# Two mixture-of-experts layers around rotary multi-head self-attention, with residuals

A Trainium2 kernel in raw Bass, and a series of changes to it. Each change is traced through the code, then its result is given.

The kernel normalises tokens in chunks of 512, routes each to experts through DRAM slots, runs the experts, then does query, key and value projection, attention, and a second routed expert stage. Each stage gives every engine its own instruction list, and explicit semaphores order producers and consumers across engines. Most buffers come in pairs indexed by `q` or in rings, so a chunk or head is prepared while the one before it is consumed. In `attention` the tensor engine computes the products for the row maxima one head and `LEAD` tiles ahead of the scores; the vector engine reduces them, gpsimd splits the maxima into three bf16 parts, and the transposed parts return as extra operand rows. The rows `ek[q][QROWS:MROWS, :]`, the buffers `vh[q]` and the tile `mp` are initialised once, with `inited` reporting the end.

## The inputs

The reference program's inputs, by name, type and shape:

~~~text
L0_attn_x: float32 [2, 2048, 256]
L0_attn_sin: float32 [1369, 16]
L0_attn_cos: float32 [1369, 16]
L0_attn_w_qkv: float32 [256, 768]
L0_attn_b_qkv: float32 [768]
L0_attn_w_proj: float32 [256, 256]
L0_attn_b_proj: float32 [256]
L0_ffn_w_router: float32 [256, 8]
L0_ffn_b_router: float32 [8]
L0_ffn_w1: float32 [8, 256, 1024]
L0_ffn_b1: float32 [8, 1024]
L0_ffn_w2: float32 [8, 1024, 256]
L0_ffn_b2: float32 [8, 256]
~~~

## The kernel

This version passes the check below. Parts that the changes do not touch are left out, as marked.

~~~python
from contextlib import ExitStack
import concourse.bass as bass
from concourse import mybir
F32, F32R, BF16, I32 = mybir.dt.float32, mybir.dt.float32r, mybir.dt.bfloat16, mybir.dt.int32
ALU = mybir.AluOpType
ACT = mybir.ActivationFunctionType
AX = mybir.AxisListType
P = 128
B, T, D = 2, 2048, 256
N = B * T
KD = D // P
H, DH = 16, 16
HALF = DH // 2
N_ROPE = 1369
PREFIX = T - N_ROPE
NE, FF = 8, 1024
KF = FF // P
CAP = int(1.25 * N / NE)
SLOT_TILES = CAP // P
TILES = N // P
CHUNK = 512
CT = CHUNK // P
NCH = N // CHUNK
BCH = T // CHUNK
ROW = D + 2
SLOTS = NE * CAP
EPS = 1e-5
NH = B * H
KT = T // P
PARTS = 3
SPLIT = 6
QROWS = SPLIT * DH
MROWS = QROWS + PARTS
LEAD = 4
FT = 4
HT = P // DH
HH = CAP // 2
def wait(eng, sem, value):
    if not isinstance(value, int) or value > 0:
        eng.wait_ge(sem, value)
def hold(eng, sem, value, passed):
    if not isinstance(value, int) or value > 0:
        eng.wait_ge(sem, value)
        eng.sem_inc(passed, 1)
class Norm:
    pass
class Steps:
    def __init__(self, eng, sem):
        self.eng, self.sem, self.base, self.n = eng, sem, 0, 0
    def add(self, ins):
        ins.then_inc(self.sem, 1)
        self.n += 1
    def settle(self):
        self.eng.wait_ge(self.sem, self.base + self.n)
    def settle_alone(self, passed):
        hold(self.eng, self.sem, self.base + self.n, passed)
    def restart(self, base):
        self.base, self.n = base, 0
def pair_loop(eng, steps, head, body, pairs):
    head()
    at = steps.n if steps else 0
    body(0, False)
    per = steps.n - at if steps else 0
    with eng.Fori(1, pairs - 1) as i:
        if steps:
            steps.restart(i * per + at)
        body(i, False)
    if steps:
        steps.restart((pairs - 1) * per + at)
    body(pairs - 1, True)
def build(nc, x, sin, cos, w_qkv, b_qkv, w_proj, b_proj, w_router, b_router, w1, b1, w2, b2, out):
    ctx = ExitStack()
    def sem(name):
        return ctx.enter_context(nc.semaphore(name))
    def pair(name):
        return [sem(f"{name}{q}") for q in range(2)]
    def sb(scope, name, shape, dt=F32):
        return scope.enter_context(nc.sbuf_tensor(name, shape, dt))
    def ps(scope, name, shape, dt=F32):
        return scope.enter_context(nc.psum_tensor(name, shape, dt))
    slots = nc.dram_tensor("slots", [SLOTS + 2 * N, ROW], F32).ap()
    resid = [nc.dram_tensor("resid0", [N + CAP, D], F32).ap(), out]
    qk_parts = nc.dram_tensor("qk_parts", [B * FT * PARTS * P, T], BF16).ap()
    max_rows = nc.dram_tensor("max_rows", [2, P, PARTS * 32], BF16).ap()
    attn = nc.dram_tensor("attn", [NH * 32, T], F32).ap()
    rden = nc.dram_tensor("rden", [NH, T], F32).ap()
    with ctx:
# ... lines 88 to 119 left out
        CONSTS = 3
# ... lines 121 to 176 left out
        def prepare(scope):
# ... lines 178 to 183 left out
            SMALL = 4 + 2 * FT
            prep = Prepare()
            def sync(sp):
# ... lines 187 to 190 left out
                for f in range(FT):
                    for s in range(2):
                        src = b_qkv[0, f * P:(f + 1) * P].rearrange("(h s d) -> s h d", h=HT, s=2)[s]
                        sp.dma_start(bqk[s * 64:(s + 1) * 64, f:f + 1], src).then_inc(small_loaded, 16)
                sp.wait_ge(tab_set, 1)
                t0, p0 = PREFIX // P, PREFIX % P
                for n, src in enumerate((cos, sin)):
                    sp.dma_start(tab[p0:P, n, t0, :], src[0:P - p0, :]).then_inc(tab_loaded, 16)
                    sp.dma_start(tab[:, n, t0 + 1:KT, :],
                                 src[P - p0:N_ROPE, :].rearrange("(t p) d -> p t d", p=P)).then_inc(tab_loaded, 16)
            def gpsimd(pool):
                nc.gpsimd.memset(tab[:, 0], 1.0)
# ... lines 203 to 244 left out
        def norm_buffers(scope, tag, XR):
            nb = Norm()
            nb.x = XR
            nb.st = [sb(scope, f"st{tag}{q}", [P, CT, 6]) for q in range(2)]
            nb.mv = [sb(scope, f"mv{tag}{q}", [P, CT, 2]) for q in range(2)]
            nb.ve = [sb(scope, f"ve{tag}{q}", [P, CT]) for q in range(2)]
            nb.rs = [sb(scope, f"rs{tag}{q}", [P, CT]) for q in range(2)]
            nb.xn = [sb(scope, f"xn{tag}{q}", [P, CT, D]) for q in range(2)]
            nb.xT = [sb(scope, f"xT{tag}{q}", [P, KD, CHUNK]) for q in range(2)]
            nb.pT = ps(scope, f"pT{tag}", [P, KD, CHUNK])
            nb.stats, nb.ve_made, nb.rstd = sem(f"stats{tag}"), sem(f"ve_made{tag}"), sem(f"rstd{tag}")
            nb.normed, nb.turned, nb.xT_ready = sem(f"normed{tag}"), sem(f"turned{tag}"), sem(f"xT_ready{tag}")
            return nb
        def norm_stats(nb, steps, c, q):
# ... lines 259 to 261 left out
            steps.settle_alone(passed[0])
            for j in range(CT):
                ins = nc.vector.bn_aggr(nb.mv[q][:, j, :], nb.st[q][:, j, :])
            ins.then_inc(nb.stats, 1)
        def norm_rstd(pool, nb, c, q):
            hold(pool, nb.stats, c + 1, passed[1])
            nc.gpsimd.tensor_scalar(nb.ve[q][:], nb.mv[q][:, :, 1], EPS, None, ALU.add).then_inc(nb.ve_made, 1)
            pool.wait_ge(nb.ve_made, c + 1)
            nc.gpsimd.tensor_tensor(out=nb.rs[q][:], in0=nb.ve[q][:], in1=mhalf[:], op=ALU.pow).then_inc(nb.rstd, 1)
        def norm_apply(dve, nb, c, q):
            wait(dve, nb.turned, c - 1)
            dve.wait_ge(nb.stats, c + 1)
            dve.wait_ge(nb.rstd, c + 1)
            for j in range(CT):
                ins = nc.vector.tensor_scalar(nb.xn[q][:, j, :], nb.x[:, bass.ds(c * CT + j, 1), :].rearrange("p a d -> p (a d)"),
                                              nb.mv[q][:, j, 0:1], nb.rs[q][:, j:j + 1], ALU.subtract, ALU.mult)
            ins.then_inc(nb.normed, 1)
        def norm_turn(pe, nb, c, q):
            pe.wait_ge(nb.normed, c + 1)
            wait(pe, nb.xT_ready, c)
            for k in range(KD):
                for j in range(CT):
                    ins = nc.tensor.transpose(nb.pT[:, k, j * P:(j + 1) * P], nb.xn[q][:, j, k * P:(k + 1) * P], ident[:])
            ins.then_inc(nb.turned, 1)
        def norm_evacuate(act, nb, c, q):
            act.wait_ge(nb.turned, c + 1)
            nc.scalar.activation(nb.xT[q][:], nb.pT[:], ACT.Copy).then_inc(nb.xT_ready, 1)
        def bank_pair(scope, name):
            banks = ps(scope, name, [P, 2, CHUNK])
            return [banks[:, q, 0:CT * NE].rearrange("p (j e) -> p j e", j=CT) for q in range(2)]
        def route(m, project, XR, start=None):
            tag = f"r{m}"
            with ExitStack() as scope:
                nb = norm_buffers(scope, tag, XR)
# ... lines 296 to 337 left out
                def _(sp):
                    if not project:
                        def load(c, q, n):
                            wait(sp, x_loaded[q], 16 * n)
                            sp.dma_start(XR[:, bass.ds(c * CT, CT), :],
                                         x[bass.ds(c * CHUNK, CHUNK), :].rearrange("(t p) d -> p t d", p=P)).then_inc(x_loaded[q], 16)
                        load(0, 0, 0)
                        load(1, 1, 0)
# ... lines 346 to 367 left out
                    def store(c):
                        sp.wait_ge(x_ready, c + 1)
                        sp.dma_start(resid[m][bass.ds(c * CHUNK, CHUNK), :].rearrange("(t p) d -> p t d", p=P),
                                     XR[:, bass.ds(c * CT, CT), :]).then_inc(x_stored, 16)
                        hold(sp, x_stored, 16 * (c + 1), passed[2])
# ... lines 373 to 388 left out
                def _(pe):
# ... lines 390 to 405 left out
                    def prefix(c, q):
# ... lines 407 to 411 left out
                        nc.tensor.matmul(pP[q], ones[:], seen_b[q][:].unsqueeze(1).to_broadcast([P, CT, NE]),
                                         start=False, stop=True).then_inc(prefixed, 1)
                    def head():
                        if project:
                            attend(0, 0)
                            attend(1, 1)
                        else:
                            start.tensor(pe)
                        norm_turn(pe, nb, 0, 0)
                        score(0, 0)
                    def body(i, last):
                        for q in range(2):
                            c = 2 * i + q
                            if project and not last:
                                attend(c + 2, q)
                            if not (last and q):
                                norm_turn(pe, nb, c + 1, 1 - q)
                            prefix(c, q)
                            if not (last and q):
                                score(c + 1, 1 - q)
                    pair_loop(pe, None, head, body, NCH // 2)
                @block.scalar
                def _(act):
                    def evacuate(c, q):
                        wait(act, logits, c - 1)
                        norm_evacuate(act, nb, c, q)
                    def body(i, last):
                        for q in range(2):
                            c = 2 * i + q
                            if not (last and q):
                                evacuate(c + 1, 1 - q)
                            act.wait_ge(less_made, c + 1)
                            nc.scalar.activation(ex[q][:], less[q][:], ACT.Exp).then_inc(exped, 1)
                            act.wait_ge(nb.normed, c + 1)
                            wait(act, scattered[q], 128 * i)
                            nc.scalar.activation(rows[q][:, :, :, 0:D], nb.xn[q][:].unsqueeze(1).to_broadcast([P, 2, CT, D]),
                                                 ACT.Copy).then_inc(row_copied, 1)
                    def head():
                        if not project:
                            start.scalar(act)
                        evacuate(0, 0)
                    pair_loop(act, None, head, body, NCH // 2)
                @block.gpsimd
                def _(pool):
                    def scatter(c, q):
                        pool.wait_ge(routed, c + 1)
                        hold(pool, row_copied, c + 1, passed[1])
                        for k in range(2):
                            for j in range(CT):
                                nc.gpsimd.indirect_dma_start(
                                    out=slots, out_offset=bass.IndirectOffsetOnAxis(ap=dest[q][:, k, j:j + 1], axis=0),
                                    in_=rows[q][:, k, j, :], in_offset=None).then_inc(scattered[q], 16)
                    def body(i, last):
                        for q in range(2):
                            if not last:
                                norm_rstd(pool, nb, 2 * i + q + 2, q)
                            scatter(2 * i + q, q)
                    def head():
                        if not project:
                            start.gpsimd(pool)
                        norm_rstd(pool, nb, 0, 0)
                        norm_rstd(pool, nb, 1, 1)
                        pool.wait_ge(slots_ready, 16 * NE * (m + 1))
                    pair_loop(pool, None, head, body, NCH // 2)
                    for q in range(2):
                        pool.wait_ge(scattered[q], 128 * (NCH // 2))
                    pool.wait_ge(spare_ready, 32)
                @block.vector
                def _(dve):
                    steps = Steps(dve, steps_sem)
                    def divide(c, q, n):
                        dve.wait_ge(o_loaded[q], 64 * (n + 1))
                        wait(dve, projected, c - 1)
                        nc.vector.tensor_tensor(out=onT[q][:], in0=num[q][:], in1=rcp[q][:], op=ALU.mult).then_inc(o_made, 1)
                    def residual(c, q, n):
                        if not project:
# ... lines 488 to 497 left out
                    def choose(c, q):
# ... lines 499 to 519 left out
                        nc.vector.tensor_tensor(out=less[q][:, :, NE], in0=top[q][:, 1, :], in1=top[q][:, 0, :],
                                                op=ALU.subtract).then_inc(less_made, 1)
                    def place(c, q, n):
                        dve.wait_ge(prefixed, c + 1)
# ... lines 524 to 552 left out
                        steps.settle()
                        nc.vector.tensor_copy(rows[q][:].bitcast(I32)[:, :, :, D + 1],
                                              tok_id[:, bass.ds(c * CT, CT)].unsqueeze(1).to_broadcast([P, 2, CT]))
                        nc.vector.tensor_tensor(out=rows[q][:, :, :, D], in0=gate[:],
                                                in1=gsum[:, 1, :].unsqueeze(1).to_broadcast([P, 2, CT]),
                                                op=ALU.mult).then_inc(routed, 1)
                    def normalise(c, q):
                        wait(dve, row_copied, c - 1)
                        norm_apply(dve, nb, c, q)
                    def head():
                        steps.add(nc.vector.memset(seen[0][:], 0.0))
                        steps.add(nc.vector.memset(seen_b[0][:], 0.0))
                        if project:
                            divide(0, 0, 0)
                            divide(1, 1, 0)
                        for c in range(2):
                            residual(c, c, 0)
                            norm_stats(nb, steps, c, c)
                        normalise(0, 0)
                        if not project:
                            dve.wait_ge(consts, CONSTS)
                            dve.wait_ge(start.first_loaded, 48)
                    def body(i, last):
                        for q in range(2):
                            c = 2 * i + q
                            if project and not last:
                                divide(c + 2, q, i + 1)
                            if not (last and q):
                                normalise(c + 1, 1 - q)
                            choose(c, q)
                            if not last:
                                residual(c + 2, q, i + 1)
                                norm_stats(nb, steps, c + 2, q)
                            place(c, q, i)
                            if project and isinstance(i, int) and c == 0:
                                dve.wait_ge(den_loaded, 16)
                                nc.vector.reciprocal(den[:], den[:]).then_inc(den_inv, 1)
                    pair_loop(dve, steps, head, body, NCH // 2)
        def experts(m):
            tag = f"e{m}"
            with ExitStack() as scope:
                prep = prepare(scope) if m == 0 else None
                XE = [sb(scope, f"XE{tag}{q}", [P, SLOT_TILES, ROW]) for q in range(2)]
                XT = [sb(scope, f"XT{tag}{p}", [P, KD, CAP], F32R) for p in ("hi", "lo")]
# ... lines 597 to 599 left out
                HRING = 2
                hf = [sb(scope, f"hf{tag}{r}", [P, CAP]) for r in range(HRING)]
                PASSES = ((0, 0), (0, 1), (1, 0))
                b1c = [sb(scope, f"b1c{tag}{q}", [P, KF]) for q in range(2)]
                Y = [sb(scope, f"Y{tag}{q}", [P, SLOT_TILES, D]) for q in range(2)]
# ... lines 605 to 617 left out
                GROUPS = [(0, 2), (2, 4), (4, 5)]
                NG = len(GROUPS)
                @block.sync
                def _(sp):
                    def load_slots(e, q):
                        sp.dma_start(XE[q][:], slots[bass.ds(e * CAP, CAP), :].rearrange("(j p) d -> p j d", p=P)).then_inc(x_in[q], 16)
                    for q in range(2):
                        load_slots(q, q)
                    if prep:
                        prep.sync(sp)
                    def body(i):
                        for q in range(2):
                            e = 2 * i + q + 2
                            sp.wait_ge(added, 16 * SLOT_TILES * (e - 1))
                            load_slots(e, q)
                            sp.wait_ge(o_out, SLOT_TILES * (e - 1))
                            load_weights(sp, e, q)
# ... lines 635 to 675 left out
                    def body(i, last):
                        for q in range(2):
                            e = 2 * i + q
                            up(e)
                            if not (last and q):
                                turn(e + 1, 1 - q, i + q, 0, 2)
                            down(e, q, 0, 1)
                            if not (last and q):
                                turn(e + 1, 1 - q, i + q, 2, NG)
                            down(e, q, 1, SLOT_TILES)
# ... lines 686 to 695 left out
                    def body(i, last):
                        for q in range(2):
                            e = 2 * i + q
                            nc.scalar.activation(b1c[q][:], b1T[:, bass.ds(e * KF, KF)], ACT.Copy).then_inc(bias_in, 1)
                            act.wait_ge(bias_in, e + 1)
                            for f in range(KF):
                                act.wait_ge(h_made, KF * e + f + 1)
                                wait(act, h_out, KF * e + f - HRING + 1)
                                nc.scalar.activation(hf[f % HRING][:].rearrange("p (h c) -> p h c", h=2), pH[:, f % 2, :, 0:HH],
                                                     ACT.Gelu, bias=b1c[q][:, f:f + 1]).then_inc(g_made, 1)
                                if f == 1:
                                    wait(act, o_made, SLOT_TILES * e)
                                    nc.scalar.activation(W2s[0][:], W2[q][:], ACT.Copy).then_inc(w2_hi, 1)
                            if not (last and q):
                                high1(e + 1, 1 - q, i + q)
# ... lines 711 to 715 left out
                    def evacuate(e, q):
                        for g, (a, b) in enumerate(GROUPS):
                            dve.wait_ge(x_turned, NG * e + g + 1)
                            wait(dve, h_made, KF * e)
                            src = pX[:, (NG * q + g) % 2, :, 0:(b - a) * P]
                            high = XT[0][:, :, a * P:b * P]
                            nc.vector.tensor_copy(high, src).then_inc(xt_hi, 1)
                            dve.wait_ge(xt_hi, NG * e + g + 1)
                            nc.vector.tensor_tensor(out=XT[1][:, :, a * P:b * P], in0=src, in1=high, op=ALU.subtract).then_inc(x_out, 1)
# ... lines 725 to 742 left out
                    def head():
                        low1(0, 0)
                        evacuate(0, 0)
                    def body(i, last):
                        for q in range(2):
                            e = 2 * i + q
                            for f in range(KF):
                                hidden(e, f)
                            if not (last and q):
                                evacuate(e + 1, 1 - q)
                            wait(dve, added, 16 * SLOT_TILES * (e - 1))
                            for j in range(SLOT_TILES):
                                result(e, q, j)
                                if j == 0 and not (last and q):
                                    low1(e + 1, 1 - q)
# ... lines 758 to 761 left out
                def _(pool):
# ... lines 763 to 765 left out
                    def low2(e, q):
                        pool.wait_ge(w2_hi, e + 1)
                        nc.gpsimd.tensor_tensor(out=W2s[1][:], in0=W2[q][:], in1=W2s[0][:], op=ALU.subtract).then_inc(w2_lo, 1)
                    def body(i, last):
                        for q in range(2):
                            e = 2 * i + q
                            low2(e, q)
                            wait(pool, added, 16 * SLOT_TILES * e)
                            for j in range(SLOT_TILES):
                                hold(pool, y_made, SLOT_TILES * e + j + 1, passed[1])
                                nc.gpsimd.indirect_dma_start(
                                    out=resid[m], out_offset=bass.IndirectOffsetOnAxis(ap=XE[q][:].bitcast(I32)[:, j, D + 1:D + 2], axis=0),
                                    in_=Y[q][:, j, :], in_offset=None, compute_op=ALU.add).then_inc(added, 16)
                    pair_loop(pool, None, lambda: None, body, NE // 2)
                    pool.wait_ge(added, 16 * SLOT_TILES * NE)
        def load_parts(sp, n, dq, dk, sm):
            for s in range(2):
                at = 0
                for part, copies in ((0, 3), (1, 2), (2, 1)):
# ... lines 785 to 788 left out
                    ks = view[(1, s) + at_head + (slice(0, copies),)].rearrange("b g h a d t -> (b g h) a d t")
                    sp.dma_start(dq[rows, :], qs.unsqueeze(0).to_broadcast([copies, HALF, T])).then_inc(sm, 16)
                    sp.dma_start(dk[rows, :], ks[0]).then_inc(sm, 16)
                    at += copies
        def qkv(VA, XR, mq0, mk0, m_loaded):
            with ExitStack() as scope:
                nb = norm_buffers(scope, "q", XR)
                RING = 4
                LAG = 2
# ... lines 798 to 811 left out
                ITEMS = 2 * FT
                @block.sync
                def _(sp):
                    def load(c, q, n):
                        wait(sp, x_loaded[q], 16 * n)
                        sp.dma_start(XR[:, bass.ds(c * CT, CT), :],
                                     resid[0][bass.ds(c * CHUNK, CHUNK), :].rearrange("(t p) d -> p t d", p=P)).then_inc(x_loaded[q], 16)
                    for q in range(2):
                        load(q, q, 0)
                    with sp.Fori(1, NCH // 2) as i:
                        for q in range(2):
                            load(2 * i + q, q, i)
                    def store(i, k0, k1):
                        for k in range(k0, k1):
                            q, f = divmod(k, FT)
                            sp.wait_ge(low, ITEMS * i + k + 1)
                            sp.wait_ge(mid, ITEMS * i + k + 1)
                            b, qc = i // 2, 2 * (i % 2) + q
                            base = (b * FT + f) * PARTS * P
                            dst = qk_parts[bass.ds(base, PARTS * P), bass.ds(qc * CHUNK, CHUNK)].rearrange("(a p) t -> p a t", a=PARTS)
                            sp.dma_start(dst, spl[k % RING][:]).then_inc(stored[k % RING], 16)
                    with sp.Fori(0, NCH // 2 - 1) as i:
                        store(i, 0, ITEMS)
                    for r in range(RING):
                        sp.wait_ge(stored[r], 16 * (ITEMS // RING) * (NCH // 2 - 1))
                    load_parts(sp, 0, mq0, mk0, m_loaded[0])
                    store(NCH // 2 - 1, 0, ITEMS)
                    for r in range(RING):
                        sp.wait_ge(stored[r], 16 * (ITEMS // RING) * (NCH // 2))
                @block.tensor
                def _(pe):
                    def turn(c, q):
                        norm_turn(pe, nb, c, q)
                    def body(i, last):
                        for q in range(2):
                            c = 2 * i + q
                            pe.wait_ge(nb.xT_ready, c + 1)
                            for f in range(FT):
                                if f == 3 and not (last and q):
                                    turn(c + 1, 1 - q)
                                wait(pe, q_read, FT * c + f - 1)
                                for k in range(KD):
                                    ins = nc.tensor.matmul(pQ[:, f % 2, :], wqk[:, k, f * P:(f + 1) * P], nb.xT[q][:, k, :],
                                                           start=(k == 0), stop=(k == KD - 1))
                                ins.then_inc(q_made, 1)
                                if f not in (1, 2):
                                    continue
                                g = f - 1
                                wait(pe, v_out, 2 * c + g - 1)
                                for j in range(2):
                                    for k in range(KD):
                                        t = 2 * g + j
                                        ins = nc.tensor.matmul(pV[:, g, j, :], nb.xT[q][:, k, t * P:(t + 1) * P], wv[:, k, :],
                                                               start=(k == 0), stop=(k == KD - 1))
                                ins.then_inc(v_made, 1)
                    pair_loop(pe, None, lambda: turn(0, 0), body, NCH // 2)
                @block.scalar
                def _(act):
                    def evacuate(c, q):
                        wait(act, q_made, FT * (c - 1))
                        norm_evacuate(act, nb, c, q)
                    def high(n, r, uses):
# ... lines 874 to 876 left out
                    def middle(n, r):
                        act.wait_ge(rem_made, n + 1)
                        nc.scalar.activation(spl[r][:, 1, :], rem[r][:], ACT.Copy).then_inc(mid, 1)
                    def body(i, last):
                        for k in range(ITEMS):
                            n = ITEMS * i + k
                            if k % FT == 3 and not (last and k >= FT):
                                evacuate(2 * i + k // FT + 1, 1 - k // FT)
                            high(n, k % RING, 2 * i + k // RING)
                            if not (isinstance(i, int) and i == 0 and k < LAG):
                                middle(n - LAG, (k - LAG) % RING)
                    pair_loop(act, None, lambda: evacuate(0, 0), body, NCH // 2)
                    total = ITEMS * (NCH // 2)
                    for n in range(total - LAG, total):
                        middle(n, n % RING)
                @block.gpsimd
                def _(pool):
                    def add(n, k):
                        pool.wait_ge(q_read, n + 1)
                        wait(pool, rem_made, n - RING + 1)
                        nc.gpsimd.tensor_tensor(out=tr[k % RING][:], in0=ta[k % 2][:], in1=tb[k % 2][:], op=ALU.add).then_inc(summed, 1)
                    def lowest(n, r):
                        pool.wait_ge(mid, n + 1)
                        nc.gpsimd.tensor_tensor(out=spl[r][:, 2, :], in0=rem[r][:], in1=spl[r][:, 1, :], op=ALU.subtract).then_inc(low, 1)
                    def body(i, last):
                        for k in range(ITEMS):
                            n = ITEMS * i + k
                            if k % FT == 0 and not (last and k >= FT):
                                norm_rstd(pool, nb, 2 * i + k // FT + 1, 1 - k // FT)
                            add(n, k)
                            if not (isinstance(i, int) and i == 0 and k < LAG + 1):
                                lowest(n - LAG - 1, (k - LAG - 1) % RING)
                    pair_loop(pool, None, lambda: norm_rstd(pool, nb, 0, 0), body, NCH // 2)
                    total = ITEMS * (NCH // 2)
                    for n in range(total - LAG - 1, total):
                        lowest(n, n % RING)
                    pool.wait_ge(nb.normed, NCH)
                    pool.wait_ge(low, total)
                @block.vector
                def _(dve):
                    steps = Steps(dve, steps_sem)
                    def stats(c, q, n):
                        hold(dve, x_loaded[q], 16 * (n + 1), passed[0])
                        norm_stats(nb, steps, c, q)
                    def rope(n, k, qc):
                        f = k % FT
                        dve.wait_ge(q_made, n + 1)
# ... lines 924 to 933 left out
                    def remainder(n, r):
                        dve.wait_ge(hi, n + 1)
                        wait(dve, low, n - RING + 1)
                        nc.vector.tensor_tensor(out=rem[r][:], in0=tr[r][:], in1=spl[r][:, 0, :], op=ALU.subtract).then_inc(rem_made, 1)
                    def head():
                        stats(0, 0, 0)
                        stats(1, 1, 0)
                        norm_apply(dve, nb, 0, 0)
                    def body(i, last):
                        for k in range(ITEMS):
                            n = ITEMS * i + k
                            q, f = divmod(k, FT)
                            c = 2 * i + q
                            more = not (last and q)
                            if f == 3 and not last:
                                stats(c + 2, q, i + 1)
                            rope(n, k, 2 * (i % 2) + q)
                            if f == 1 and more:
                                norm_apply(dve, nb, c + 1, 1 - q)
                            if not (isinstance(i, int) and i == 0 and k < LAG):
                                remainder(n - LAG, (k - LAG) % RING)
                            if f in (1, 2):
                                g = f - 1
                                dve.wait_ge(v_made, 2 * c + g + 1)
                                nc.vector.tensor_tensor(out=VA[:, bass.ds(c * CT + 2 * g, 2), :], in0=pV[:, g],
                                                        in1=bv[:].unsqueeze(1).to_broadcast([P, 2, D]), op=ALU.add).then_inc(v_out, 1)
                    pair_loop(dve, steps, head, body, NCH // 2)
                    total = ITEMS * (NCH // 2)
                    for n in range(total - LAG, total):
                        remainder(n, n % RING)
                    dve.wait_ge(v_out, 2 * NCH)
        def attention(VA, XR, mq0, mk0, m_loaded):
            with ExitStack() as scope:
# ... lines 967 to 970 left out
                RING = 4
# ... lines 972 to 981 left out
                MB = 3
# ... lines 983 to 994 left out
                HALFS = 2 * KT
                MS = 4 * KT
                def maxima_of(n, u):
                    return (n + 1, u + LEAD) if u + LEAD < KT else (n + 2, u + LEAD - KT)
                def exists(h):
                    return not isinstance(h, int) or h < NH
                def run(eng, body, steps=None):
                    body(-1, 1)
                    if steps:
# ... lines 1004 to 1018 left out
                def _(sp):
# ... lines 1020 to 1027 left out
                    def body(n, q):
# ... lines 1029 to 1048 left out
                        if exists(n + 1):
                            max_to_rows(n + 1, 1 - q)
                            if exists(n + 3):
                                sp.wait_ge(m_reduced, MS * (n + 2))
                                load_parts(sp, n + 3, mq[1 - q], mk[1 - q], m_loaded[1 - q])
                    def store(h, q):
                        sp.wait_ge(o_out, h + 1)
                        sp.dma_start(attn[bass.ds(h * 32, 32), :].rearrange("r (j t) -> j r t", j=4), oe[q][:]).then_inc(o_stored[q], 16)
                    run(sp, body)
                    store(NH - 1, 1)
# ... lines 1059 to 1062 left out
                def _(pe):
                    def maxima(h, t, q, j0, j1):
                        if t == 0 and j0 == 0:
                            pe.wait_ge(m_loaded[q], 192 * ((h - q) // 2 + 1 if isinstance(h, int) else h // 2 + 1))
                        for j in range(j0, j1):
                            s = 4 * t + j
                            wait(pe, m_reduced, MS * h + (s - MB + 1 if s else 0))
                            nc.tensor.matmul(pM[:, s % MB, :], mq[q][:, t * P:(t + 1) * P], mk[q][:, j * CHUNK:(j + 1) * CHUNK],
                                             start=True, stop=True).then_inc(m_scored, 1)
                    def scores(n, u, g, q):
                        wait(pe, exped, HALFS * n + 2 * u + g - 1)
                        for j in range(2):
                            ins = nc.tensor.matmul(pS[:, g, j, :], ek[q][:, u * P:(u + 1) * P],
                                                   eq[q][:, (2 * g + j) * CHUNK:(2 * g + j + 1) * CHUNK], start=True, stop=True)
                        ins.then_inc(scored, 1)
# ... lines 1078 to 1080 left out
                            pe.wait_ge(v_ready, n + 1)
                            wait(pe, o_out, n)
                        for j in range(4):
                            ins = nc.tensor.matmul(pO[32 * j:32 * (j + 1), :], vh[q][:, u, :], pt[u % RING][:, j * CHUNK:(j + 1) * CHUNK],
                                                   start=(u == 0), stop=(u == KT - 1))
                        ins.then_inc(summed, 1)
                    for t in range(LEAD):
                        maxima(0, t, 0, 0, 4)
                    def body(n, q):
                        real = not (isinstance(n, int) and n < 0)
                        for u in range(KT):
                            h, t = maxima_of(n, u)
                            mqq = 1 - q if t >= LEAD else q
                            if real:
                                if u == 0:
                                    half = n // 2
                                    if isinstance(n, int) and n == 0:
                                        pe.wait_ge(inited, 1)
                                    pe.wait_ge(e_loaded[q], 192 * (half + 1))
                                    pe.wait_ge(m_rows[q], 48 * (half + 1))
                                scores(n, u, 0, q)
                            if exists(h):
                                maxima(h, t, mqq, 0, 2)
                            if real:
                                scores(n, u, 1, q)
                            if exists(h):
                                maxima(h, t, mqq, 2, 3)
                            if real and u:
                                values(n, u - 1, q)
                            elif real and not (isinstance(n, int) and n == 0):
                                values(n - 1, KT - 1, 1 - q)
                            if exists(h):
                                maxima(h, t, mqq, 3, 4)
# ... lines 1114 to 1116 left out
                def _(act):
                    def evacuate(h, q, uses):
                        act.wait_ge(summed, KT * (h + 1))
                        wait(act, o_stored[q], 16 * uses)
                        nc.scalar.activation(oe[q][:], pO[:], ACT.Copy).then_inc(o_out, 1)
                    def body(n, q):
                        if isinstance(n, int) and n < 0:
                            return
                        for u in range(KT):
                            wait(act, summed, KT * n + u - RING + 1)
                            for g in range(2):
                                act.wait_ge(scored, HALFS * n + 2 * u + g + 1)
                                nc.scalar.activation(pt[u % RING][:, g * 1024:(g + 1) * 1024], pS[:, g], ACT.Exp,
                                                     scale=DH ** -0.5).then_inc(exped, 1)
                            if u == 0 and not (isinstance(n, int) and n == 0):
                                evacuate(n - 1, 1 - q, (n - 1) // 2)
# ... lines 1133 to 1135 left out
                def _(dve):
                    def reduce(h, t, q):
                        for j in range(4):
                            s = 4 * t + j
                            dve.wait_ge(m_scored, MS * h + s + 1)
                            nc.vector.tensor_reduce(out=mx4[q][:, t, j:j + 1], in_=pM[:, s % MB, :], axis=AX.X,
                                                    op=ALU.max).then_inc(m_reduced, 1)
                    for t in range(LEAD):
                        reduce(0, t, 0)
                    def body(n, q):
                        for u in range(KT):
                            h, t = maxima_of(n, u)
                            if exists(h):
                                reduce(h, t, 1 - q if t >= LEAD else q)
                                if t == KT - 1:
                                    dve.wait_ge(m_reduced, MS * (h + 1))
                                    wait(dve, m_parted, h)
                                    nc.vector.tensor_reduce(out=mx[:], in_=mx4[1 - q][:], axis=AX.X, op=ALU.max).then_inc(m_done, 1)
                            if u == KT - 3 and exists(n + 1):
                                dve.wait_ge(m_parted, n + 2)
                                wait(dve, max_stored, 16 * (n + 1))
                                nc.vector.transpose(mt[:], mp[:]).then_inc(m_turned, 1)
                        if isinstance(n, int) and n == NH - 3:
                            dve.wait_ge(den_loaded, 16)
                            nc.vector.reciprocal(den[:], den[:]).then_inc(den_inv, 1)
                    run(dve, body)
                @block.gpsimd
                def _(pool):
                    steps = Steps(pool, pool_steps)
                    def split_maxima(h):
# ... lines 1166 to 1169 left out
                            steps.settle_alone(passed[1])
                            steps.add(nc.gpsimd.tensor_copy(mp[:, a, 0:KT], ma[:, a]))
                            steps.settle()
                            steps.add(nc.gpsimd.tensor_tensor(out=ma[:, a + 1], in0=ma[:, a], in1=mp[:, a, 0:KT], op=ALU.subtract))
                        steps.settle_alone(passed[1])
                        nc.gpsimd.tensor_copy(mp[:, 2, 0:KT], ma[:, 2]).then_inc(m_parted, 1)
                    for q in range(2):
                        steps.add(nc.gpsimd.memset(ek[q][QROWS:MROWS, :], 1.0))
                        steps.settle()
                        steps.add(nc.gpsimd.memset(vh[q][:], 1.0))
                        steps.settle()
                    nc.gpsimd.memset(mp[:], 0.0).then_inc(inited, 1)
                    pool.wait_ge(inited, 1)
                    def body(n, q):
                        if exists(n + 1):
                            hold(pool, summed, KT * n, passed[1])
                            b = (n + 1) // H
                            h0 = ((n + 1) % H) * DH
                            src = VA[:, bass.ds(b * KT, KT), bass.ds(h0, DH)]
                            nc.gpsimd.tensor_copy(vh[1 - q][:, :, 0:DH], src).then_inc(v_ready, 1)
                            split_maxima(n + 1)
                        if not (isinstance(n, int) and n < 0):
                            xs = XR[:, bass.ds(n, 1), :].rearrange("p a d -> p (a d)")
                            nc.gpsimd.tensor_tensor(out=xs, in0=xs, in1=bp[:], op=ALU.add).then_inc(bias_added, 1)
                    run(pool, body, steps)
                    pool.wait_ge(bias_added, TILES)
        with ExitStack() as scope:
            XR = sb(scope, "XR0", [P, TILES, D])
            route(0, False, XR, setup(scope))
        experts(0)
        with ExitStack() as scope:
            XR = sb(scope, "XR1", [P, TILES, D])
            with ExitStack() as inner:
                VA = sb(inner, "VA", [P, TILES, D])
# ... lines 1204 to 1210 left out
_INS = ["L0_attn_x", "L0_attn_sin", "L0_attn_cos", "L0_attn_w_qkv", "L0_attn_b_qkv", "L0_attn_w_proj", "L0_attn_b_proj",
        "L0_ffn_w_router", "L0_ffn_b_router", "L0_ffn_w1", "L0_ffn_b1", "L0_ffn_w2", "L0_ffn_b2"]
def kernel(**inputs):
# ... lines 1214 to 1220 left out
    for name in _INS:
# ... lines 1222 to 1224 left out
        args.append(nc.dram_tensor(name, a.shape, mybir.dt.from_np(a.dtype), kind="ExternalInput").ap())
    out = nc.dram_tensor("out", (N + CAP, D), F32, kind="ExternalOutput").ap()
# ... lines 1227 to 1230 left out
~~~

## The check

Each version is built for the chip and then run in the instruction-level simulator with its race detector on. The run must end, and the outputs must be finite and agree with the reference within bounds. A version can fail by a data race (a PSUM bank conflict among them), a semaphore race, a deadlock, NaN or inf, wrong values, a read of memory that it has not written, or a refusal by the build. The simulator fills memory that was never written with NaN and refuses most reads of bytes that still belong to an earlier tile.

## Change 1, to the kernel above

~~~diff
--- before.py
+++ after.py
@@ -821,8 +821,8 @@
                     with sp.Fori(1, NCH // 2) as i:
                         for q in range(2):
                             load(2 * i + q, q, i)
-                    def store(i, k0, k1):
-                        for k in range(k0, k1):
+                    with sp.Fori(0, NCH // 2) as i:
+                        for k in range(ITEMS):
                             q, f = divmod(k, FT)
                             sp.wait_ge(low, ITEMS * i + k + 1)
                             sp.wait_ge(mid, ITEMS * i + k + 1)
@@ -830,12 +830,9 @@
                             base = (b * FT + f) * PARTS * P
                             dst = qk_parts[bass.ds(base, PARTS * P), bass.ds(qc * CHUNK, CHUNK)].rearrange("(a p) t -> p a t", a=PARTS)
                             sp.dma_start(dst, spl[k % RING][:]).then_inc(stored[k % RING], 16)
-                    with sp.Fori(0, NCH // 2 - 1) as i:
-                        store(i, 0, ITEMS)
                     for r in range(RING):
                         sp.wait_ge(stored[r], 16 * (ITEMS // RING) * (NCH // 2 - 1))
                     load_parts(sp, 0, mq0, mk0, m_loaded[0])
-                    store(NCH // 2 - 1, 0, ITEMS)
                     for r in range(RING):
                         sp.wait_ge(stored[r], 16 * (ITEMS // RING) * (NCH // 2))
                 @block.tensor
@@ -1094,8 +1091,6 @@
                             if real:
                                 if u == 0:
                                     half = n // 2
-                                    if isinstance(n, int) and n == 0:
-                                        pe.wait_ge(inited, 1)
                                     pe.wait_ge(e_loaded[q], 192 * (half + 1))
                                     pe.wait_ge(m_rows[q], 48 * (half + 1))
                                 scores(n, u, 0, q)
@@ -1140,6 +1135,10 @@
                             dve.wait_ge(m_scored, MS * h + s + 1)
                             nc.vector.tensor_reduce(out=mx4[q][:, t, j:j + 1], in_=pM[:, s % MB, :], axis=AX.X,
                                                     op=ALU.max).then_inc(m_reduced, 1)
+                    for q in range(2):
+                        nc.vector.memset(vh[q][:], 1.0)
+                        nc.vector.memset(ek[q][QROWS:MROWS, :], 1.0)
+                    nc.vector.memset(mp[:], 0.0).then_inc(inited, 1)
                     for t in range(LEAD):
                         reduce(0, t, 0)
                     def body(n, q):
@@ -1173,12 +1172,6 @@
                             steps.add(nc.gpsimd.tensor_tensor(out=ma[:, a + 1], in0=ma[:, a], in1=mp[:, a, 0:KT], op=ALU.subtract))
                         steps.settle_alone(passed[1])
                         nc.gpsimd.tensor_copy(mp[:, 2, 0:KT], ma[:, 2]).then_inc(m_parted, 1)
-                    for q in range(2):
-                        steps.add(nc.gpsimd.memset(ek[q][QROWS:MROWS, :], 1.0))
-                        steps.settle()
-                        steps.add(nc.gpsimd.memset(vh[q][:], 1.0))
-                        steps.settle()
-                    nc.gpsimd.memset(mp[:], 0.0).then_inc(inited, 1)
                     pool.wait_ge(inited, 1)
                     def body(n, q):
                         if exists(n + 1):
~~~

The change folds the last `qk_parts` stores into one loop ahead of `load_parts`, moves the `vh`, `ek` and `mp` memsets to the vector engine, and drops the tensor engine's `inited` wait. Two things are to be checked: whether the `stored[r]` waits before `load_parts` cover every store it reads, and whether `scores` and `values` are still ordered after the memsets of `ek` and `vh`.

The loop makes `NCH // 2` = 4 trips of `ITEMS` = 8 stores, so each `stored[r]` receives eight stores, 128 in all. Head 0 is in batch 0, which trips 0 and 1 write (`b` is `i // 2`). The wait before `load_parts` asks for 16 * 2 * 3 = 96. The Trainium skill's "DMA: Bandwidth & Descriptors" warns that transfers in flight together can fill such a count early. Here a slot's stores do not overlap: each reads `spl[k % RING]` and raises `stored[k % RING]`, which the scalar engine's `high` waits for before refilling the slot, and that refilling, which passes the race detector in the kernel, is untouched. A slot's seventh store follows its sixth's completion, so 96 means that trips 0 to 2 have landed.

The five vector memsets precede `reduce(0, t, 0)`. That queue is strict FIFO, by the skill's "PSUM — Partial Sum Buffer". `maxima` at `s = 3` waits for `m_reduced` at 1, raised behind the memsets, and every `scores` and `values` follows it. gpsimd's `pool.wait_ge(inited, 1)` keeps its copy into `vh` and its split into `mp` behind them too.

Verdict: it passes the check.

Result: the version passed the check.

## Change 2, to the kernel above

~~~diff
--- before.py
+++ after.py
@@ -249,6 +249,8 @@
             nb.mv = [sb(scope, f"mv{tag}{q}", [P, CT, 2]) for q in range(2)]
             nb.ve = [sb(scope, f"ve{tag}{q}", [P, CT]) for q in range(2)]
             nb.rs = [sb(scope, f"rs{tag}{q}", [P, CT]) for q in range(2)]
+            nb.shift = [sb(scope, f"shift{tag}{q}", [P, CT]) for q in range(2)]
+            nb.shifted = sem(f"shifted{tag}")
             nb.xn = [sb(scope, f"xn{tag}{q}", [P, CT, D]) for q in range(2)]
             nb.xT = [sb(scope, f"xT{tag}{q}", [P, KD, CHUNK]) for q in range(2)]
             nb.pT = ps(scope, f"pT{tag}", [P, KD, CHUNK])
@@ -265,16 +267,22 @@
             ins.then_inc(nb.stats, 1)
         def norm_rstd(pool, nb, c, q):
             hold(pool, nb.stats, c + 1, passed[1])
+            hold(pool, nb.normed, c - 1, passed[1])
             nc.gpsimd.tensor_scalar(nb.ve[q][:], nb.mv[q][:, :, 1], EPS, None, ALU.add).then_inc(nb.ve_made, 1)
             pool.wait_ge(nb.ve_made, c + 1)
             nc.gpsimd.tensor_tensor(out=nb.rs[q][:], in0=nb.ve[q][:], in1=mhalf[:], op=ALU.pow).then_inc(nb.rstd, 1)
-        def norm_apply(dve, nb, c, q):
-            wait(dve, nb.turned, c - 1)
+        def norm_shift(dve, nb, c, q):
             dve.wait_ge(nb.stats, c + 1)
             dve.wait_ge(nb.rstd, c + 1)
+            wait(dve, nb.normed, c - 1)
+            nc.vector.scalar_tensor_tensor(out=nb.shift[q][:], in0=nb.mv[q][:, :, 0], scalar=-1.0, in1=nb.rs[q][:],
+                                           op0=ALU.mult, op1=ALU.mult).then_inc(nb.shifted, 1)
+        def norm_apply(act, nb, c, q):
+            wait(act, nb.turned, c - 1)
+            act.wait_ge(nb.shifted, c + 1)
             for j in range(CT):
-                ins = nc.vector.tensor_scalar(nb.xn[q][:, j, :], nb.x[:, bass.ds(c * CT + j, 1), :].rearrange("p a d -> p (a d)"),
-                                              nb.mv[q][:, j, 0:1], nb.rs[q][:, j:j + 1], ALU.subtract, ALU.mult)
+                ins = nc.scalar.activation(nb.xn[q][:, j, :], nb.x[:, bass.ds(c * CT + j, 1), :].rearrange("p a d -> p (a d)"),
+                                           ACT.Identity, bias=nb.shift[q][:, j:j + 1], scale=nb.rs[q][:, j:j + 1])
             ins.then_inc(nb.normed, 1)
         def norm_turn(pe, nb, c, q):
             pe.wait_ge(nb.normed, c + 1)
@@ -439,6 +447,8 @@
                         for q in range(2):
                             c = 2 * i + q
                             if not (last and q):
+                                wait(act, row_copied, c)
+                                norm_apply(act, nb, c + 1, 1 - q)
                                 evacuate(c + 1, 1 - q)
                             act.wait_ge(less_made, c + 1)
                             nc.scalar.activation(ex[q][:], less[q][:], ACT.Exp).then_inc(exped, 1)
@@ -449,6 +459,7 @@
                     def head():
                         if not project:
                             start.scalar(act)
+                        norm_apply(act, nb, 0, 0)
                         evacuate(0, 0)
                     pair_loop(act, None, head, body, NCH // 2)
                 @block.gpsimd
@@ -568,7 +579,7 @@
                         for c in range(2):
                             residual(c, c, 0)
                             norm_stats(nb, steps, c, c)
-                        normalise(0, 0)
+                        norm_shift(dve, nb, 0, 0)
                         if not project:
                             dve.wait_ge(consts, CONSTS)
                             dve.wait_ge(start.first_loaded, 48)
@@ -578,7 +589,7 @@
                             if project and not last:
                                 divide(c + 2, q, i + 1)
                             if not (last and q):
-                                normalise(c + 1, 1 - q)
+                                norm_shift(dve, nb, c + 1, 1 - q)
                             choose(c, q)
                             if not last:
                                 residual(c + 2, q, i + 1)
@@ -883,9 +894,14 @@
                             if k % FT == 3 and not (last and k >= FT):
                                 evacuate(2 * i + k // FT + 1, 1 - k // FT)
                             high(n, k % RING, 2 * i + k // RING)
+                            if k % FT == 1 and not (last and k >= FT):
+                                norm_apply(act, nb, 2 * i + k // FT + 1, 1 - k // FT)
                             if not (isinstance(i, int) and i == 0 and k < LAG):
                                 middle(n - LAG, (k - LAG) % RING)
-                    pair_loop(act, None, lambda: evacuate(0, 0), body, NCH // 2)
+                    def head():
+                        norm_apply(act, nb, 0, 0)
+                        evacuate(0, 0)
+                    pair_loop(act, None, head, body, NCH // 2)
                     total = ITEMS * (NCH // 2)
                     for n in range(total - LAG, total):
                         middle(n, n % RING)
@@ -938,7 +954,7 @@
                     def head():
                         stats(0, 0, 0)
                         stats(1, 1, 0)
-                        norm_apply(dve, nb, 0, 0)
+                        norm_shift(dve, nb, 0, 0)
                     def body(i, last):
                         for k in range(ITEMS):
                             n = ITEMS * i + k
@@ -948,8 +964,8 @@
                             if f == 3 and not last:
                                 stats(c + 2, q, i + 1)
                             rope(n, k, 2 * (i % 2) + q)
-                            if f == 1 and more:
-                                norm_apply(dve, nb, c + 1, 1 - q)
+                            if f == 0 and more:
+                                norm_shift(dve, nb, c + 1, 1 - q)
                             if not (isinstance(i, int) and i == 0 and k < LAG):
                                 remainder(n - LAG, (k - LAG) % RING)
                             if f in (1, 2):
@@ -1151,7 +1167,7 @@
                                     dve.wait_ge(m_reduced, MS * (h + 1))
                                     wait(dve, m_parted, h)
                                     nc.vector.tensor_reduce(out=mx[:], in_=mx4[1 - q][:], axis=AX.X, op=ALU.max).then_inc(m_done, 1)
-                            if u == KT - 3 and exists(n + 1):
+                            if u == KT - LEAD and exists(n + 1):
                                 dve.wait_ge(m_parted, n + 2)
                                 wait(dve, max_stored, 16 * (n + 1))
                                 nc.vector.transpose(mt[:], mp[:]).then_inc(m_turned, 1)
~~~

The change moves `norm_apply` to the scalar engine, fed by a new vector-engine `norm_shift`, and issues the `mt` transpose at `u == KT - LEAD`. Two things are to be checked: whether `rs`, `shift` and `xn` are rewritten only after their last readers finish, and whether the new waits on `shifted`, `normed` and `row_copied` form no cycle across the engines in `route` and `qkv`.

`norm_rstd` for chunk c rewrites `rs[q]`, last used for chunk c - 2. Its hold asks `normed` for c - 1, raised by that chunk's last activation, on a strict FIFO queue and after its `shifted`. `norm_shift` asks the same count before rewriting `shift[q]`. `norm_apply` asks `turned` for c - 1, so the transposes have read `xn[q]`. In `route`, `wait(act, row_copied, c)` ahead of chunk c + 1 covers the copy of chunk c - 1. Every rewrite follows its last reader.

In `route`, the vector engine issues `norm_shift` for c + 1 before `choose(c, q)`. The scalar engine applies it before waiting on `less_made`, and `row_copied` at c is its own earlier increment. gpsimd's new hold for c + 1 asks for chunk c - 1. In `qkv`, the shift follows item 0, the apply follows `high` of item 1, and the tensor engine asks for the result at `f == 3`, after issuing the `f = 1` matmuls. All waits point backwards.

With `LEAD` 4, `m_done` comes at `u` = 11, ahead of the transpose at 12. The split that the transpose awaits holds on `summed` at 16n, raised at `u` = 0 of the tensor engine's body, so it needs none of the reductions now behind the transpose.

Verdict: it passes the check.

Result: the version passed the check.

## Change 3, to the kernel above

~~~diff
--- before.py
+++ after.py
@@ -31,7 +31,8 @@
 SPLIT = 6
 QROWS = SPLIT * DH
 MROWS = QROWS + PARTS
-LEAD = 4
+LEAD = 5
+EARLY = 4
 FT = 4
 HT = P // DH
 HH = CAP // 2
@@ -286,6 +287,14 @@
         def norm_evacuate(act, nb, c, q):
             act.wait_ge(nb.turned, c + 1)
             nc.scalar.activation(nb.xT[q][:], nb.pT[:], ACT.Copy).then_inc(nb.xT_ready, 1)
+        def load_sums(sp, i, q, num, rcp, o_loaded):
+            b, qc = i // 2, 2 * (i % 2) + q
+            for k in range(KD):
+                h0 = b * H + k * HT
+                src = attn[bass.ds(h0 * 32, HT * 32), bass.ds(qc * CHUNK, CHUNK)]
+                sp.dma_start(num[q][:, k], src.rearrange("(h r) t -> h r t", r=32)[:, 0:DH, :]).then_inc(o_loaded[q], 16)
+                src = rden[bass.ds(h0, HT), bass.ds(qc * CHUNK, CHUNK)]
+                sp.dma_start(rcp[q][:, k], src.unsqueeze(1).to_broadcast([HT, DH, CHUNK])).then_inc(o_loaded[q], 16)
         def bank_pair(scope, name):
             banks = ps(scope, name, [P, 2, CHUNK])
             return [banks[:, q, 0:CT * NE].rearrange("p (j e) -> p j e", j=CT) for q in range(2)]
~~~

The change raises `LEAD` from 4 to 5, so that `maxima` runs one tile further ahead, and adds a constant `EARLY` and a helper `load_sums`. Two things are to be checked: whether `mq`, `mk` and `mx4` hold the right head when `maxima_of` crosses to the next one, and whether the vector engine issues `m_done` before its `m_parted` wait at `u == KT - 3`.

With `LEAD` 5, both engines first run tiles 0 to 4 of head 0. In `body(n, q)`, `maxima_of` gives tiles 5 to 15 of head n + 1 at `u` = 0 to 10, then tiles 0 to 4 of head n + 2. The test `t >= LEAD` is true exactly for head n + 1, so both engines use index `1 - q` for it and `q` for head n + 2. `mq[1 - q]` and `mk[1 - q]` are refilled with head n + 3 after `m_reduced` reaches `MS * (n + 2)`, when head n + 1 is fully reduced. `mx4[q]` takes head n + 2 from `u` = 11; head n was folded into `mx` in the previous body, and that body's `m_parted` wait at `u` = 13 covers the reduction. The buffers hold the right heads.

`m_done` is issued where `t == KT - 1`, now `u` = 10, and the `m_parted` wait stays at `u` = 13. gpsimd's hold on `summed` asks 16n, which `values(n - 1, KT - 1, 1 - q)` raises at `u` = 0 of the tensor engine's body, before the matmuls of tile 15. The split needs no later vector instruction. `EARLY` and `load_sums` are definitions and issue nothing themselves.

Verdict: it passes the check.

Result: the version passed the check.

## Change 4, to the kernel above

~~~diff
--- before.py
+++ after.py
@@ -1094,8 +1094,6 @@
                             if real:
                                 if u == 0:
                                     half = n // 2
-                                    if isinstance(n, int) and n == 0:
-                                        pe.wait_ge(inited, 1)
                                     pe.wait_ge(e_loaded[q], 192 * (half + 1))
                                     pe.wait_ge(m_rows[q], 48 * (half + 1))
                                 scores(n, u, 0, q)
~~~

The change removes the tensor engine's wait on `inited` ahead of the first `scores` in `attention`. Two things are to be checked: whether the waits on `e_loaded` and `m_rows` order `scores` after the gpsimd memset of `ek[q][QROWS:MROWS, :]`, and whether the wait on `v_ready` orders `values` after the gpsimd memset of `vh`.

gpsimd ends each memset of `ek[q][QROWS:MROWS, :]` and `vh[q]` with `steps.settle()`, memsets `mp`, passes `pool.wait_ge(inited, 1)`, and only then enters `body(-1, 1)`. There the split of head 0 raises `m_parted` to 1. The vector engine waits for that value at `u` = 13 of its own first body, having reduced tiles 0 and 1 of head 1, so `m_reduced` stands at 72. Tiles 2 and 3 are reduced behind that wait. In the tensor engine's first body, the last matmul of `maxima` has `s` = 15 of head 1 and waits for `m_reduced` at 64 + 13 = 77, a count from tile 3. The first `scores` follows this matmul, so it is ordered after both `ek` memsets, whatever `e_loaded` and `m_rows` add.

`values` holds `pe.wait_ge(v_ready, n + 1)`, which for head 0 asks for 1. That increment belongs to gpsimd's copy into `vh[0]`, issued after the settled memsets of both `vh` buffers. The ones outside columns `0:DH` are therefore in place as well, and the removed wait ordered nothing that these chains do not.

Verdict: it passes the check.

Result: the version passed the check.

## Change 5, on top of change 1

~~~diff
--- before.py
+++ after.py
@@ -1081,6 +1081,7 @@
                             ins = nc.tensor.matmul(pO[32 * j:32 * (j + 1), :], vh[q][:, u, :], pt[u % RING][:, j * CHUNK:(j + 1) * CHUNK],
                                                    start=(u == 0), stop=(u == KT - 1))
                         ins.then_inc(summed, 1)
+                    pe.wait_ge(inited, 1)
                     for t in range(LEAD):
                         maxima(0, t, 0, 0, 4)
                     def body(n, q):
@@ -1091,6 +1092,8 @@
                             if real:
                                 if u == 0:
                                     half = n // 2
+                                    if isinstance(n, int) and n == 0:
+                                        pe.wait_ge(inited, 1)
                                     pe.wait_ge(e_loaded[q], 192 * (half + 1))
                                     pe.wait_ge(m_rows[q], 48 * (half + 1))
                                 scores(n, u, 0, q)
~~~

The change adds a tensor-engine wait on `inited` before the first `maxima` and restores the one before the first `scores`. Two things are to be checked: whether the vector engine reaches its increment of `inited` without waiting on anything the tensor engine has yet to do, and whether that increment, on the memset of `mp`, also covers the earlier memsets of `vh` and `ek`.

In the version it starts from, the vector engine's list in `attention` opens with the loop of memsets over `vh[q]` and `ek[q][QROWS:MROWS, :]`, then `nc.vector.memset(mp[:], 0.0).then_inc(inited, 1)`. Its first wait, on `m_scored`, is inside `reduce`, called after them. In `qkv` the same engine ends on `v_out` at 16, which it raises itself from `v_made` matmuls that stand ahead of the new wait in the tensor engine's list. The increment of `inited` therefore depends on no `maxima`. Once it arrives, the first `maxima` runs and the vector engine's `reduce(0, 0, 0)` gets its `m_scored`.

The memset of `mp` is the fifth of five on one queue. The Trainium skill's "PSUM — Partial Sum Buffer" states that the vector engine's queue is strict FIFO and that an increment attached to an engine instruction fires on completion. `inited` at 1 thus covers both `vh` and both `ek` buffers. The restored wait before the first `scores` and gpsimd's `pool.wait_ge(inited, 1)` also ask for 1; `wait_ge` does not lower the count, so all three pass.

Verdict: it passes the check.

Result: the version passed the check.
